# A change to a kernel

A Trainium2 kernel in raw Bass for eight cores. Each change is traced through the code before it is run; then its result is given, and at the end why.

## The inputs

From the reference program:

~~~python
kernel_name = 'mk_sandwich_d1_jaxref_2048_9138f5'
~~~

The reference program's inputs, by name, type and shape, before any split over the cores:

~~~text
L0_attn_hidden_states: float32 [4, 2048, 2048]
L0_attn_wq_a: float32 [2048, 64]
L0_attn_q_a_norm_w: float32 [64]
L0_attn_wq_b: float32 [64, 2048]
L0_attn_wkv_a: float32 [2048, 128]
L0_attn_kv_a_norm_w: float32 [64]
L0_attn_wkv_b: float32 [64, 2048]
L0_attn_wo: float32 [1024, 2048]
L0_ffn_W: float32 [2048, 2048]
L0_ffn_b: float32 [2048]
L0_ffn_lora_A: float32 [8, 16, 2048]
L0_ffn_lora_B: float32 [8, 2048, 16]
L0_ffn_gate_w: float32 [8, 2048]
L0_ffn_gate_b: float32 [8]
~~~

## The kernel

This version passes the check below. Parts that the changes do not touch are left out, as marked.

~~~python
import contextlib
import math
import numpy as np
import concourse.bass as bass
import concourse.mybir as mybir
from concourse.bass_utils import run_bass_kernel_spmd
F32 = mybir.dt.float32
BF16 = mybir.dt.bfloat16
AF = mybir.ActivationFunctionType
ALU = mybir.AluOpType
AX = mybir.AxisListType
D = 2048
SEQ = 2048
NB = 4
NH = 16
RT_F = 16
RT_O = 8
NQ = 1024
NE = 6
LAG = 3
SCALE = 128.0 ** -0.5
EPS_LN = 1e-5
EPS_RMS = 1e-6
ACT_PRJ = [9 * (rt + 1) if rt < RT_O else 9 * RT_O + 5 * (rt - RT_O + 1) for rt in range(RT_F)]
def _yarn_cos_sin(seq_len=SEQ, dim=64):
    ROPE_BASE, FACTOR = 10000.0, 40.0
    BETA_FAST, BETA_SLOW = 32.0, 1.0
    ORIG_MAX, MSCALE = 4096, 0.707
    def mscale(scale, m=1.0):
        if scale <= 1:
            return 1.0
        return 0.1 * m * math.log(scale) + 1.0
    exponents = np.arange(0, dim, 2, dtype=np.float64) / dim
    freq_extra = 1.0 / ROPE_BASE ** exponents
    freq_inter = 1.0 / (FACTOR * ROPE_BASE ** exponents)
    def corr_dim(num_rot):
        return dim * math.log(ORIG_MAX / (num_rot * 2 * math.pi)) / (2 * math.log(ROPE_BASE))
    low = max(math.floor(corr_dim(BETA_FAST)), 0)
    high = min(math.ceil(corr_dim(BETA_SLOW)), dim - 1)
# ... lines 40 to 50 left out
    sin_signed[0:32] *= -1.0
    return np.ascontiguousarray(cos), np.ascontiguousarray(sin_signed)
_PERM = np.arange(64).reshape(32, 2).T.reshape(64).copy()
_PERM_ROT = _PERM[(np.arange(64) + 32) % 64].copy()
class Ev:
    def __init__(self, st, nc, name):
        self.sem = st.enter_context(nc.semaphore(name))
        self.n = 0
    def after(self, inst):
        inst.then_inc(self.sem, 1)
        self.n += 1
        return self.n
def build_full():
    nc = bass.Bass("TRN2", target_bir_lowering=False)
    def din(name, shape):
        return nc.dram_tensor(name, shape, F32, kind="ExternalInput").ap()
    x_full = din("x_full", [SEQ, D])
    wqkva_d = din("wqkva", [D, 192])
    wqbaug_d = din("wqbaug", [64, NH * 128])
    qnw_d = din("qnw", [64, 1])
    kvnw_d = din("kvnw", [64, 1])
    wqnt_d = din("wqnt", [64, NH * 64])
    wknt_d = din("wknt", [64, NH * 64])
    wkvbv_d = din("wkvbv", [64, NH * 64])
    wo_d = din("wo", [NH * 64, D])
    wt_d = din("wt", [D, D])
    agw_d = din("agw", [D, 136])
    bcat_d = din("bcat", [128, D])
    brow_d = din("brow", [1, D])
    gateb_d = din("gateb", [128, 8])
    cosk_d = din("cosk", [64, SEQ])
    sink_d = din("sink", [64, SEQ])
    ident_d = din("ident", [128, 128])
    ones_d = din("ones1", [1, 128])
    out_d = nc.dram_tensor("out", [NQ, D], F32, kind="ExternalOutput").ap()
    xmid_d = nc.dram_tensor("xmid", [NQ, D], F32, kind="Internal").ap()
    with contextlib.ExitStack() as ST:
        E = ST.enter_context
        def sem(name):
            return E(nc.semaphore(name))
        def sb(st, name, shape, dt=BF16):
            return st.enter_context(nc.sbuf_tensor(name, shape, dt))
        ident_b = sb(ST, "ident_b", [128, 128])
        ones_b = sb(ST, "ones_b", [1, 128])
        ones_f = sb(ST, "ones_f", [65, 1], F32)
        brow_b = sb(ST, "brow_b", [1, D])
        gateb_b = sb(ST, "gateb_b", [128, 8], F32)
        qnw_b = sb(ST, "qnw_b", [64, 1], F32)
        kvnw_b = sb(ST, "kvnw_b", [64, 1], F32)
        eps_b = sb(ST, "eps_b", [128, 1], F32)
        eps_r = sb(ST, "eps_r", [128, 1], F32)
        st6b = [sb(ST, f"st6b{i}", [128, 24], F32) for i in range(2)]
        mvb = [sb(ST, f"mvb{i}", [128, 2], F32) for i in range(2)]
        rstdb = [sb(ST, f"rstdb{i}", [128, 1], F32) for i in range(2)]
        Wt_sb = [sb(ST, f"Wt{t}", [128, D]) for t in range(8)]
        wo_b = sb(ST, "wo_b", [128, 8 * D])
        woL = [sb(ST, f"woL{p}", [128, NQ]) for p in range(8)]
        ST12 = contextlib.ExitStack()
        cT = sb(ST12, "cT", [128, SEQ])
        rqT = sb(ST12, "rqT", [64, NQ])
        Vsb = [sb(ST12, f"V{rt}", [128, 1040]) for rt in range(RT_F)]
        cosk_b = sb(ST12, "cosk_b", [64, SEQ])
        sink_b = sb(ST12, "sink_b", [64, SEQ])
        wqnt_b = sb(ST12, "wqnt_b", [64, NH * 64])
        wknt_b = sb(ST12, "wknt_b", [64, NH * 64])
        wqbaug_b = sb(ST12, "wqbaug_b", [64, NH * 192])
        ST1 = contextlib.ExitStack()
        wqkva_b = sb(ST1, "wqkva_b", [128, RT_F * 192])
        wkvbv_b = sb(ST1, "wkvbv_b", [64, NH * 64])
        xtmp = [sb(ST1, f"xtmp{i}", [128, D], F32) for i in range(3)]
        lnb = [sb(ST1, f"lnb{i}", [128, D]) for i in range(2)]
        slab = [sb(ST1, f"slab{i}", [128, D]) for i in range(2)]
        prj = [sb(ST1, f"prj{i}", [128, 192]) for i in range(2)]
        sqs = [sb(ST1, f"sqs{i}", [128, 64], F32) for i in range(2)]
        st6 = [sb(ST1, f"st6{i}", [128, 24], F32) for i in range(2)]
        mv = [sb(ST1, f"mv{i}", [128, 2], F32) for i in range(2)]
        rstd = [sb(ST1, f"rstd{i}", [128, 1], F32) for i in range(6)]
        nbias = [sb(ST1, f"nbias{i}", [128, 1], F32) for i in range(2)]
        kpF = sb(ST1, "kpF", [64, SEQ])
        krx = sb(ST1, "krx", [64, SEQ])
        psP = ST1.enter_context(nc.psum_tensor("psP", [128, 1024], F32))
        psC = ST1.enter_context(nc.psum_tensor("psC", [128, 512], F32))
        psQ = ST1.enter_context(nc.psum_tensor("psQ", [128, 512], F32))
        psV = [ST1.enter_context(nc.psum_tensor(f"psV{i}", [128, 1024], F32)) for i in range(2)]
        ST1.close()
        ST2 = contextlib.ExitStack()
        QX = [sb(ST2, f"QX{i}", [128, NQ]) for i in range(2)]
        eS = [sb(ST2, f"eS{i}", [128, NQ]) for i in range(NE)]
        O_s = sb(ST2, "O_s", [65, NQ], F32)
        recT_b = sb(ST2, "recT_b", [128, 8])
        u_s = sb(ST2, "u_s", [64, 512], F32)
        t_s = sb(ST2, "t_s", [64, 512], F32)
        psS = [ST2.enter_context(nc.psum_tensor(f"psS{i}", [128, 1024], F32)) for i in range(2)]
        psO = [ST2.enter_context(nc.psum_tensor(f"psO{i}", [128, 512], F32)) for i in range(3)]
        psPr = ST2.enter_context(nc.psum_tensor("psPr", [128, 512], F32))
        ST2.close()
        ST12.close()
        xre = [sb(ST, f"xre{i}", [128, D], F32) for i in range(2)]
        lnT2 = [sb(ST, f"lnT2_{q}", [128, D]) for q in range(RT_O)]
        xaT = sb(ST, "xaT", [128, RT_O * 128])
        agw_b = sb(ST, "agw_b", [128, RT_F * 136])
        st6c = [sb(ST, f"st6c{i}", [128, 24], F32) for i in range(2)]
        mvc = [sb(ST, f"mvc{i}", [128, 2], F32) for i in range(2)]
        rstdc = [sb(ST, f"rstdc{i}", [128, 1], F32) for i in range(2)]
        nbc = [sb(ST, f"nbc{i}", [128, 1], F32) for i in range(2)]
        lg = sb(ST, "lg", [128, 8], F32)
        m1 = sb(ST, "m1", [128, 1], F32)
        m2 = sb(ST, "m2", [128, 1], F32)
        msk1 = sb(ST, "msk1", [128, 8], F32)
        msk2 = sb(ST, "msk2", [128, 8], F32)
        l2t = sb(ST, "l2t", [128, 8], F32)
        g1 = sb(ST, "g1", [128, 1], F32)
        g2 = sb(ST, "g2", [128, 1], F32)
        w8 = sb(ST, "w8", [128, 8], F32)
        e2s = sb(ST, "e2s", [128, 1], F32)
        xaw = [sb(ST, f"xaw{i}", [128, 128]) for i in range(2)]
        w128 = sb(ST, "w128", [128, 128], F32)
        for t in range(8, RT_F):
# ... lines 169 to 173 left out
        STw = contextlib.ExitStack()
        psW = [STw.enter_context(nc.psum_tensor(f"psW{i}", [128, 2048], F32)) for i in range(2)]
        STw.close()
        STt = contextlib.ExitStack()
        psT2 = [STt.enter_context(nc.psum_tensor(f"psT2{i}", [128, 1024], F32)) for i in range(2)]
        psA2 = [STt.enter_context(nc.psum_tensor(f"psA2_{i}", [128, 512], F32)) for i in range(2)]
        psXT = STt.enter_context(nc.psum_tensor("psXT", [128, 512], F32))
        STt.close()
        psF = [ST.enter_context(nc.psum_tensor(f"psF{i}", [128, 2048], F32)) for i in range(2)]
        d_small, d_rope, d_wq = sem("d_small"), sem("d_rope"), sem("d_wq")
        d_wqk, d_wkvbv, d_ident = sem("d_wqk"), sem("d_wkvbv"), sem("d_ident")
        d_rows, d_wqkva = sem("d_rows"), sem("d_wqkva")
        d_x = [sem(f"d_x{i}") for i in range(3)]
        d_wo, d_agw, d_bcat = sem("d_wo"), sem("d_agw"), sem("d_bcat")
        d_wt = [sem(f"d_wt{t}") for t in range(RT_F)]
        d_xre = [sem(f"d_xre{i}") for i in range(2)]
        d_xmid = [sem(f"d_xmid{i}") for i in range(2)]
        d_xr2 = [sem(f"d_xr2{i}") for i in range(2)]
        d_out = [sem(f"d_out{i}") for i in range(2)]
        p_eps, p_V1 = sem("p_eps"), sem("p_V1")
        v_wq, v_stat, v_nb, v_slab = sem("v_wq"), sem("v_stat"), sem("v_nb"), sem("v_slab")
        a_lnrs, a_rstd, a_ln, a_slab = sem("a_lnrs"), sem("a_rstd"), sem("a_ln"), sem("a_slab")
        t_T, t_C, t_P, t_V = sem("t_T"), sem("t_C"), sem("t_P"), sem("t_V")
        v_ct, a_V, v_rope = sem("v_ct"), sem("a_V"), sem("v_rope")
        t_wqk, v_wqk, p_one = sem("t_wqk"), sem("v_wqk"), sem("p_one")
        t_S, t_O, t_Qa, t_Qb = sem("t_S"), sem("t_O"), sem("t_Qa"), sem("t_Qb")
        t_den, t_BC, a_exp = sem("t_den"), sem("t_BC"), sem("a_exp")
        v_qa, v_qx, v_oev, v_rec, v_wol = sem("v_qa"), sem("v_qx"), sem("v_oev"), sem("v_rec"), sem("v_wol")
        t_W, v_mvb, a_rb, v_res, v_mvc, a_rc = sem("t_W"), sem("v_mvb"), sem("a_rb"), sem("v_res"), sem("v_mvc"), sem("a_rc")
        v_nbc, a_ln2 = sem("v_nbc"), sem("a_ln2")
        t_T2, a_ev, v_ev, t_A = sem("t_T2"), sem("a_ev"), sem("v_ev"), sem("t_A")
        v_e2, a_e2, v_xaw, t_XT, v_xaT = sem("v_e2"), sem("a_e2"), sem("v_xaw"), sem("t_XT"), sem("v_xaT")
        t_F, v_mvf, a_rf, v_out = sem("t_F"), sem("v_mvf"), sem("a_rf"), sem("v_out")
        vs = Ev(ST, nc, "v_self")
        as_ = Ev(ST, nc, "a_self")
        blk = E(nc.Block())
        @blk.sync
        def _sync(sp):
            for dst, src in ((qnw_b, qnw_d), (kvnw_b, kvnw_d), (gateb_b, gateb_d)):
                sp.dma_start(out=dst[:, :], in_=src[:, :]).then_inc(d_small, 16)
            for rt in range(RT_F):
                if rt >= 3:
                    sp.wait_ge(a_ln, rt - 2)
                sp.dma_start(out=xtmp[rt % 3][:, :],
                             in_=x_full[rt * 128:(rt + 1) * 128, :]).then_inc(d_x[rt % 3], 16)
            sp.wait_ge(v_wol, 2 * NH)
            for q in range(RT_O):
                if q >= 2:
                    sp.wait_ge(d_xmid[q % 2], 16 * (q // 2))
                    sp.wait_ge(a_ln2, q - 1)
                sp.dma_start(out=xre[q % 2][:, :],
                             in_=x_full[q * 128:(q + 1) * 128, :]).then_inc(d_xre[q % 2], 16)
            for q in range(RT_O):
                sp.wait_ge(d_xmid[q % 2], 16 * (q // 2 + 1))
                if q < 2:
                    sp.wait_ge(d_xmid[q % 2], 16 * (RT_O // 2))
                    sp.wait_ge(a_ln2, RT_O)
                else:
                    sp.wait_ge(d_out[q % 2], 16 * (q // 2))
                sp.dma_start(out=xre[q % 2][:, :],
                             in_=xmid_d[q * 128:(q + 1) * 128, :]).then_inc(d_xr2[q % 2], 16)
        @blk.gpsimd
        def _pool(pl):
            pl.dma_start(out=cosk_b[:, :], in_=cosk_d[:, :]).then_inc(d_rope, 16)
            pl.dma_start(out=sink_b[:, :], in_=sink_d[:, :]).then_inc(d_rope, 16)
            pl.dma_start(out=wqbaug_b[:, :].rearrange("p (h c) -> p h c", c=192)[:, :, 64:192],
                         in_=wqbaug_d.rearrange("p (h c) -> p h c", c=128)).then_inc(d_wq, 16)
            pl.dma_start(out=wqnt_b[:, :], in_=wqnt_d[:, :]).then_inc(d_wqk, 16)
            pl.dma_start(out=wknt_b[:, :], in_=wknt_d[:, :]).then_inc(d_wqk, 16)
            pl.dma_start(out=wkvbv_b[:, :], in_=wkvbv_d[:, :]).then_inc(d_wkvbv, 16)
            pl.memset(eps_b[:, :], EPS_LN).then_inc(p_eps, 1)
            pl.memset(eps_r[:, :], EPS_RMS).then_inc(p_eps, 1)
            pl.memset(ones_f[:, :], 1.0).then_inc(p_one, 1)
            pl.dma_start(out=ident_b[:, :], in_=ident_d[:, :]).then_inc(d_ident, 16)
            pl.dma_start(out=ones_b[:, :], in_=ones_d[:, :]).then_inc(d_rows, 16)
            pl.dma_start(out=brow_b[:, :], in_=brow_d[:, :]).then_inc(d_rows, 16)
            pl.dma_start(out=wqkva_b[:, :].rearrange("p (t c) -> p t c", c=192),
                         in_=wqkva_d.rearrange("(t p) c -> p t c", p=128)).then_inc(d_wqkva, 16)
            for rt in range(RT_F):
                pl.memset(Vsb[rt][:, :], 1.0).then_inc(p_V1, 1)
            pl.wait_ge(v_rope, 1)
            pl.dma_start(out=wo_b[:, :].rearrange("p (t c) -> p t c", c=D),
                         in_=wo_d.rearrange("(t p) c -> p t c", p=128)).then_inc(d_wo, 16)
            for t in range(8):
                pl.dma_start(out=Wt_sb[t][:, :],
                             in_=wt_d[t * 128:(t + 1) * 128, :]).then_inc(d_wt[t], 16)
            pl.wait_ge(v_wol, 2 * NH)
            for t in range(8, RT_F):
                pl.dma_start(out=Wt_sb[t][:, :],
                             in_=wt_d[t * 128:(t + 1) * 128, :]).then_inc(d_wt[t], 16)
            pl.dma_start(out=agw_b[:, :].rearrange("p (t c) -> p t c", c=136),
                         in_=agw_d.rearrange("(t p) c -> p t c", p=128)).then_inc(d_agw, 16)
            for q in range(RT_O):
                pl.wait_ge(v_res, q + 1)
                pl.dma_start(out=xmid_d[q * 128:(q + 1) * 128, :],
                             in_=xre[q % 2][:, :]).then_inc(d_xmid[q % 2], 16)
            pl.wait_ge(t_T2, 4 * RT_O)
            pl.dma_start(out=bcat_b[:, :], in_=bcat_d[:, :]).then_inc(d_bcat, 16)
            for q in range(RT_O):
                pl.wait_ge(v_out, q + 1)
                pl.dma_start(out=out_d[q * 128:(q + 1) * 128, :],
                             in_=xre[q % 2][:, :]).then_inc(d_out[q % 2], 16)
            pl.wait_ge(d_out[0], 16 * (RT_O // 2))
            pl.wait_ge(d_out[1], 16 * (RT_O // 2))
        @blk.tensor
        def _tensor(te):
# ... lines 280 to 294 left out
            def project(rt):
# ... lines 296 to 298 left out
                for g in range(4):
                    if g % 2 == 0:
                        te.wait_ge(a_slab, 2 * rt + g // 2 + 1)
                    else:
                        te.wait_ge(v_slab, 2 * rt + g // 2 + 1)
                    for t in range(g * 4, (g + 1) * 4):
# ... lines 305 to 308 left out
            def flip(rt):
                i2 = rt % 2
                te.wait_ge(as_.sem, ACT_PRJ[rt])
                if rt >= 1:
                    te.wait_ge(v_ct, rt)
                mm = te.matmul(psQ[:, 0:128], prj[i2][:, 0:128], ident_b[:, :], start=True, stop=True)
                if rt < RT_O:
                    mm = te.matmul(psQ[0:64, 128:256], prj[i2][:, 128:192], ident_b[:, :],
                                   start=True, stop=True)
                mm.then_inc(t_P, 1)
            def values(rt):
                pv = psV[rt % 2]
                te.wait_ge(v_ct, rt + 1)
                if rt >= 2:
                    te.wait_ge(a_V, rt - 1)
                te.matmul(pv[:, 0:512], cT[0:64, rt * 128:(rt + 1) * 128], wkvbv_b[:, 0:512],
                          start=True, stop=True)
                te.matmul(pv[:, 512:1024], cT[0:64, rt * 128:(rt + 1) * 128], wkvbv_b[:, 512:1024],
                          start=True, stop=True).then_inc(t_V, 1)
            def merge_qk():
                te.wait_ge(d_wqk, 32)
                for h in range(NH):
                    mm = te.matmul(psV[0][0:64, h * 64:(h + 1) * 64], wqnt_b[:, h * 64:(h + 1) * 64],
                                   wknt_b[:, h * 64:(h + 1) * 64], start=True, stop=True)
                mm.then_inc(t_wqk, 1)
            te.wait_ge(d_ident, 16)
            for rt in range(RT_F):
                transposes(rt)
                if rt == 0:
                    merge_qk()
                if rt == 1:
                    te.wait_ge(d_wqkva, 16)
                if rt >= 1:
                    project(rt - 1)
                if rt >= 2:
                    flip(rt - 2)
                if rt == 3:
                    te.wait_ge(d_wkvbv, 16)
                    te.wait_ge(v_wqk, 1)
                if rt >= 3:
                    values(rt - 3)
            project(RT_F - 1)
            flip(RT_F - 2)
            values(RT_F - 3)
            flip(RT_F - 1)
            values(RT_F - 2)
            values(RT_F - 1)
            def query_a(h, c):
                mm = te.matmul(psPr[:, :], wqbaug_b[:, h * 192:h * 192 + 128],
                               rqT[:, c * 512:(c + 1) * 512], start=True, stop=True)
                if c == 1:
                    mm._wait_ge(v_qx, 2 * h + 1)
                elif h == 1:
                    mm._wait_ge(v_qx, 2)
                elif h >= 3:
                    mm._wait_ge(v_wol, 2 * (h - 2))
                elif h == 2:
                    mm._wait_ge(v_qx, 4)
                mm.then_inc(t_Qa, 1)
            def query_b(h, c):
                te.matmul(psPr[0:64, :], wqbaug_b[:, h * 192 + 128:h * 192 + 192],
                          rqT[:, c * 512:(c + 1) * 512], start=True,
                          stop=True).then_inc(t_Qb, 1)._wait_ge(v_qa, 2 * h + c + 1)
            def den_flip(h):
                te.wait_ge(v_oev, 2 * h + 2)
                if h + 2 < NH:
                    te.wait_ge(v_qx, 2 * (h + 2) + 2)
                else:
                    te.wait_ge(v_wol, 2 * h)
                for c in range(8):
                    mm = te.matmul(psPr[:, c:c + 1], O_s[64:65, c * 128:(c + 1) * 128],
                                   ones_f[64:65, 0:1], start=True, stop=True)
                mm.then_inc(t_den, 1)
            def rec_spread(h, half):
                if half == 0:
                    te.wait_ge(v_rec, h + 1)
                else:
                    te.wait_ge(v_wol, 2 * h + 1)
                for c in range(4):
                    mm = te.matmul(psPr[0:64, c * 128:(c + 1) * 128],
                                   bass.AP(recT_b, 4 * half + c, [[8, 128], [0, 64]]),
                                   ident_b[:, :], start=True, stop=True)
                mm.then_inc(t_BC, 1)
            def scores(g):
                h, kt = divmod(g, RT_F)
                if kt == 0:
                    te.wait_ge(v_qx, 2 * h + 2)
                for c in range(2):
                    mm = te.matmul(psS[g % 2][:, c * 512:(c + 1) * 512],
                                   cT[:, kt * 128:(kt + 1) * 128],
                                   QX[h % 2][:, c * 512:(c + 1) * 512], start=True, stop=True)
                    if c == 0 and g >= 2:
                        mm._wait_ge(a_exp, g - 1)
                mm.then_inc(t_S, 1)
            def attend(g):
                h, kt = divmod(g, RT_F)
                for c in range(2):
                    i = 2 * h + c
                    mm = te.matmul(psO[i % 3][0:65, :], Vsb[kt][:, h * 65:(h + 1) * 65],
                                   eS[g % NE][:, c * 512:(c + 1) * 512], start=(kt == 0),
                                   stop=(kt == RT_F - 1), skip_group_check=True)
                    if kt == 0 and i >= 3:
                        mm._wait_ge(v_oev, i - 2)
                    if kt == RT_F - 1:
                        mm.then_inc(t_O, 1)
            te.wait_ge(v_wq, 1)
            te.wait_ge(p_one, 1)
            te.wait_ge(d_rows, 32)
            te.wait_ge(v_rope, 1)
            te.wait_ge(a_V, RT_F)
            query_a(0, 0)
            query_b(0, 0)
            query_a(0, 1)
            query_b(0, 1)
            for g in range(NH * RT_F):
                h, kt = divmod(g, RT_F)
                scores(g)
                if g >= LAG:
                    attend(g - LAG)
                if h + 1 < NH:
                    if kt == 0:
                        query_a(h + 1, 0)
                    if kt == 2:
                        query_b(h + 1, 0)
                    if kt == 5:
                        query_a(h + 1, 1)
                    if kt == 7:
                        query_b(h + 1, 1)
                if h > 0:
                    if kt == 9:
                        den_flip(h - 1)
                    if kt == 10:
                        rec_spread(h - 1, 0)
                    if kt == 12:
                        rec_spread(h - 1, 1)
            te.wait_ge(a_exp, NH * RT_F)
            for g in range(NH * RT_F - LAG, NH * RT_F):
                attend(g)
            den_flip(NH - 1)
            rec_spread(NH - 1, 0)
            rec_spread(NH - 1, 1)
            te.wait_ge(v_wol, 2 * NH)
            te.wait_ge(d_wo, 16)
            for q in range(RT_O):
                if q >= 2:
                    te.wait_ge(v_res, q - 1)
                for p in range(8):
                    for c in range(4):
                        mm = te.matmul(psW[q % 2][:, c * 512:(c + 1) * 512],
                                       woL[p][:, q * 128:(q + 1) * 128],
                                       wo_b[:, p * D + c * 512:p * D + (c + 1) * 512],
                                       start=(p == 0), stop=(p == 7), skip_group_check=True)
                mm.then_inc(t_W, 1)
            def flip2(q, bi):
                te.wait_ge(a_ln2, q + 1)
                if q >= 1:
                    if bi % 2 == 0:
                        te.wait_ge(a_ev, 2 * (q - 1) + bi // 2 + 1)
                    else:
                        te.wait_ge(v_ev, 2 * (q - 1) + bi // 2 + 1)
                for t in range(4):
                    tt = bi * 4 + t
# ... lines 471 to 475 left out
            def gate(q):
                if q >= 2:
                    te.wait_ge(v_xaw, q - 1)
                for g in range(4):
                    if g % 2 == 0:
                        te.wait_ge(a_ev, 2 * q + g // 2 + 1)
                    else:
                        te.wait_ge(v_ev, 2 * q + g // 2 + 1)
                    for t in range(g * 4, (g + 1) * 4):
# ... lines 485 to 488 left out
            def flip_xa(q):
                te.wait_ge(v_xaw, q + 1)
                if q >= 1:
                    te.wait_ge(v_xaT, q)
                te.matmul(psXT[:, 0:128], xaw[q % 2][:, :], ident_b[:, :], start=True,
                          stop=True).then_inc(t_XT, 1)
# ... lines 495 to 536 left out
        def _scalar(ac):
# ... lines 538 to 550 left out
            def slab_out(rt, bi):
                i2 = rt % 2
                ac.wait_ge(t_T, 4 * rt + bi + 1)
                if rt >= 2:
                    ac.wait_ge(t_C, rt - 1)
                ac.activation(slab[i2][:, bi * 512:(bi + 1) * 512],
                              psP[:, 0:512], AF.Identity).then_inc(a_slab, 1)
            def rms(dst, col, src, i2):
                n = as_.after(ac.activation(sqs[i2][:, :], src, AF.Square,
                                            accum_out=rstd[col][:, 0:1]))
                ac.wait_ge(as_.sem, n)
                n = as_.after(ac.activation(rstd[col][:, :], rstd[col][:, :], AF.Ln,
                                            scale=1.0 / 64.0, bias=eps_r[:, 0:1]))
                ac.wait_ge(as_.sem, n)
                n = as_.after(ac.activation(rstd[col][:, :], rstd[col][:, :], AF.Exp, scale=-0.5))
                ac.wait_ge(as_.sem, n)
                return as_.after(ac.activation(dst, src, AF.Identity, scale=rstd[col][:, 0:1]))
            def norms(rt):
                i2 = rt % 2
                ac.wait_ge(t_C, rt + 1)
                if rt >= 2:
                    ac.wait_ge(t_P, rt - 1)
                rms(prj[i2][:, 0:64], 2 + i2, psC[:, 0:64], i2)
                n = as_.after(ac.activation(prj[i2][:, 64:128], psC[:, 64:128], AF.Identity))
                if rt < RT_O:
                    n = rms(prj[i2][:, 128:192], 4 + i2, psC[:, 128:192], i2)
                assert n == ACT_PRJ[rt]
            def values_out(rt):
                ac.wait_ge(t_V, rt + 1)
                ac.activation(Vsb[rt][:, :].rearrange("p (h c) -> p h c", c=65)[:, :, 0:64],
                              psV[rt % 2][:, 0:1024].rearrange("p (h c) -> p h c", c=64),
                              AF.Identity).then_inc(a_V, 1)
# ... lines 583 to 599 left out
            for g in range(NH * RT_F):
                ac.activation(eS[g % NE][:, :], psS[g % 2][:, :], AF.Exp,
                              scale=SCALE).then_inc(a_exp, 1)._wait_ge(t_S, g + 1)
            for q in range(RT_O):
                qb = q % 2
# ... lines 605 to 615 left out
                ac.activation(ln2b[q][:, :], xre[qb][:, :], AF.Identity, bias=nbc[qb][:, 0:1],
                              scale=rstdc[qb][:, 0:1]).then_inc(a_ln2, 1)
            def flip2_out(q, bi):
                ac.wait_ge(t_T2, 4 * q + bi + 1)
                half = bi // 2
                ac.activation(lnT2[q][:, bi * 512:(bi + 1) * 512],
                              psT2[0][:, half * 512:(half + 1) * 512], AF.Identity).then_inc(a_ev, 1)
            def gate_exp(q):
                ac.wait_ge(v_e2, q + 1)
                ac.activation(e2s[:, :], e2s[:, :], AF.Exp).then_inc(a_e2, 1)
            for q in range(RT_O):
                flip2_out(q, 0)
                flip2_out(q, 2)
                if q >= 1:
                    gate_exp(q - 1)
            gate_exp(RT_O - 1)
            for q in range(RT_O):
                qb = q % 2
                ac.wait_ge(v_mvf, q + 1)
                n = as_.after(ac.activation(rstdb[qb][:, :], mvb[qb][:, 1:2], AF.Ln,
                                            bias=eps_b[:, 0:1]))
                ac.wait_ge(as_.sem, n)
                ac.activation(rstdb[qb][:, :], rstdb[qb][:, :], AF.Exp, scale=-0.5).then_inc(a_rf, 1)
        @blk.vector
        def _vector(ve):
            ve.wait_ge(d_wq, 16)
            ve.wait_ge(d_small, 48)
            wq3 = wqbaug_b[:, :].rearrange("p (h c) -> p h c", c=192)
            ve.tensor_scalar(wq3[:, :, 64:192], wq3[:, :, 64:192], qnw_b[:, 0:1], None,
                             ALU.mult).then_inc(v_wq, 1)
            def ln_stats(rt):
                i2 = rt % 2
                ve.wait_ge(d_x[rt % 3], 16 * (rt // 3 + 1))
                for i in range(4):
                    n = vs.after(ve.bn_stats(st6[i2][:, i * 6:(i + 1) * 6],
                                             xtmp[rt % 3][:, i * 512:(i + 1) * 512]))
                ve.wait_ge(vs.sem, n)
                if rt >= 2:
                    ve.wait_ge(a_lnrs, rt - 1)
                ve.bn_aggr(mv[i2][:, :], st6[i2][:, :]).then_inc(v_stat, 1)
            def ln_bias(rt):
                i2 = rt % 2
                ve.wait_ge(a_rstd, rt + 1)
                if rt >= 2:
                    ve.wait_ge(a_ln, rt - 1)
                ve.scalar_tensor_tensor(nbias[i2][:, :], mv[i2][:, 0:1], -1.0, rstd[i2][:, :],
                                        ALU.mult, ALU.mult).then_inc(v_nb, 1)
            def slab_out(rt, bi):
                i2 = rt % 2
                ve.wait_ge(t_T, 4 * rt + bi + 1)
                if rt >= 2:
                    ve.wait_ge(t_C, rt - 1)
                ve.tensor_copy(slab[i2][:, bi * 512:(bi + 1) * 512],
                               psP[:, 512:1024]).then_inc(v_slab, 1)
            def latents(rt):
                ve.wait_ge(t_P, rt + 1)
                cols = slice(rt * 128, (rt + 1) * 128)
                if rt < RT_O:
                    ve.tensor_copy(rqT[:, cols], psQ[0:64, 128:256])
                ve.tensor_copy(kpF[:, cols], psQ[64:128, 0:128])
                ve.tensor_scalar(cT[0:64, cols], psQ[0:64, 0:128], kvnw_b[:, 0:1], None,
                                 ALU.mult).then_inc(v_ct, 1)
            ln_stats(0)
            ln_bias(0)
            for rt in range(RT_F):
                if rt + 1 < RT_F:
                    ln_stats(rt + 1)
                if rt == 2:
                    ve.wait_ge(t_wqk, 1)
                    ve.tensor_scalar(wq3[:, :, 0:64],
                                     psV[0][0:64, :].rearrange("p (h c) -> p h c", c=64),
                                     qnw_b[:, 0:1], None, ALU.mult).then_inc(v_wqk, 1)
                slab_out(rt, 1)
                slab_out(rt, 3)
                if rt + 1 < RT_F:
                    ln_bias(rt + 1)
                if rt >= 2:
                    latents(rt - 2)
            latents(RT_F - 2)
            latents(RT_F - 1)
            ve.wait_ge(v_ct, RT_F)
            ve.wait_ge(d_rope, 32)
            ve.tensor_copy(krx[0:32, :], kpF[32:64, :])
            n = vs.after(ve.tensor_copy(krx[32:64, :], kpF[0:32, :]))
            ve.wait_ge(vs.sem, n)
            ve.tensor_tensor(krx[:, :], krx[:, :], sink_b[:, :], ALU.mult)
            n = vs.after(ve.tensor_tensor(kpF[:, :], kpF[:, :], cosk_b[:, :], ALU.mult))
            ve.wait_ge(vs.sem, n)
            ve.wait_ge(t_V, RT_F)
            ve.tensor_tensor(cT[64:128, :], kpF[:, :], krx[:, :], ALU.add).then_inc(v_rope, 1)
            def query_a(h, c):
                cols = slice(c * 512, (c + 1) * 512)
                ve.wait_ge(t_Qa, 2 * h + c + 1)
                if h >= 2 and c == 0:
                    ve.wait_ge(t_S, (h - 1) * RT_F)
                ve.tensor_copy(QX[h % 2][0:64, cols], psPr[0:64, :])
                ve.tensor_tensor(u_s[:, :], psPr[64:128, :], cosk_b[:, cols],
                                 ALU.mult).then_inc(v_qa, 1)
            def query_b(h, c):
                cols = slice(c * 512, (c + 1) * 512)
                ve.wait_ge(t_Qb, 2 * h + c + 1)
                n = vs.after(ve.tensor_tensor(t_s[:, :], psPr[0:64, :], sink_b[:, cols], ALU.mult))
                ve.wait_ge(vs.sem, n)
                ve.tensor_tensor(QX[h % 2][64:128, cols], u_s[:, :], t_s[:, :],
                                 ALU.add).then_inc(v_qx, 1)
            def heads_evict(h, c):
                i = 2 * h + c
                ve.wait_ge(t_O, i + 1)
                if h >= 1:
                    ve.wait_ge(v_wol, 2 * (h - 1) + c + 1)
                ve.tensor_copy(O_s[:, c * 512:(c + 1) * 512],
                               psO[i % 3][0:65, :]).then_inc(v_oev, 1)
            def inverse(h):
                ve.wait_ge(t_den, h + 1)
                with nc.allow_low_precision(reason="1/denom stored bf16 for the broadcast matmul"):
                    ve.reciprocal(recT_b[:, :], psPr[:, 0:8]).then_inc(v_rec, 1)
            def heads_out(h, c):
                p, ph = h // 2, h % 2
                cols = slice(c * 512, (c + 1) * 512)
                ve.wait_ge(v_oev, 2 * h + 2)
                ve.wait_ge(t_BC, 2 * h + c + 1)
                ve.tensor_tensor(woL[p][ph * 64:(ph + 1) * 64, cols], O_s[0:64, cols],
                                 psPr[0:64, :], ALU.mult).then_inc(v_wol, 1)
            query_a(0, 0)
            query_b(0, 0)
            query_a(0, 1)
            query_b(0, 1)
            for h in range(NH):
                if h + 1 < NH:
                    query_a(h + 1, 0)
                if h > 0:
                    heads_evict(h - 1, 0)
                    heads_evict(h - 1, 1)
                if h + 1 < NH:
                    query_b(h + 1, 0)
                    query_a(h + 1, 1)
                    query_b(h + 1, 1)
                if h > 0:
                    inverse(h - 1)
                    heads_out(h - 1, 0)
                    heads_out(h - 1, 1)
            heads_evict(NH - 1, 0)
            heads_evict(NH - 1, 1)
            inverse(NH - 1)
            heads_out(NH - 1, 0)
            heads_out(NH - 1, 1)
            for q in range(RT_O):
                qb = q % 2
# ... lines 764 to 771 left out
                n = vs.after(ve.tensor_scalar(psW[qb][:, :], psW[qb][:, :], mvb[qb][:, 0:1],
                                              rstdb[qb][:, 0:1], ALU.subtract, op1=ALU.mult))
                ve.wait_ge(vs.sem, n)
                ve.wait_ge(d_xre[qb], 16 * (q // 2 + 1))
# ... lines 776 to 784 left out
                ve.scalar_tensor_tensor(nbc[qb][:, :], mvc[qb][:, 0:1], -1.0, rstdc[qb][:, :],
                                        ALU.mult, ALU.mult).then_inc(v_nbc, 1)
            def flip2_out(q, bi):
                ve.wait_ge(t_T2, 4 * q + bi + 1)
                half = bi // 2
                ve.tensor_copy(lnT2[q][:, bi * 512:(bi + 1) * 512],
                               psT2[1][:, half * 512:(half + 1) * 512]).then_inc(v_ev, 1)
            def gate_a(q):
                ve.wait_ge(t_A, q + 1)
                n = vs.after(ve.tensor_tensor(lg[:, :], psA2[q % 2][:, 128:136], gateb_b[:, :],
                                              ALU.add))
                ve.wait_ge(vs.sem, n)
            def gate_m1(q):
                n = vs.after(ve.reduce_max(m1[:, :], lg[:, :], axis=AX.X))
                ve.wait_ge(vs.sem, n)
            def gate_l2(q):
                n = vs.after(ve.tensor_scalar(msk1[:, :], lg[:, :], m1[:, 0:1], None, ALU.is_ge))
                ve.wait_ge(vs.sem, n)
                n = vs.after(ve.scalar_tensor_tensor(l2t[:, :], msk1[:, :], -1e9, lg[:, :], ALU.mult,
                                                     ALU.add))
                ve.wait_ge(vs.sem, n)
            def gate_w(q):
# ... lines 807 to 812 left out
                ve.wait_ge(vs.sem, n)
                n = vs.after(ve.reciprocal(g1[:, :], g1[:, :]))
                ve.wait_ge(vs.sem, n)
                ve.tensor_tensor(g2[:, :], e2s[:, :], g1[:, :], ALU.mult)
                n = vs.after(ve.tensor_scalar(w8[:, :], msk1[:, :], g1[:, 0:1], None, ALU.mult))
                ve.wait_ge(vs.sem, n)
                n = vs.after(ve.scalar_tensor_tensor(w8[:, :], msk2[:, :], g2[:, 0:1], w8[:, :],
                                                     ALU.mult, ALU.add))
                ve.wait_ge(vs.sem, n)
                n = vs.after(ve.tensor_copy(w128[:, :].rearrange("p (a b) -> p a b", a=8),
# ... lines 823 to 826 left out
                ve.tensor_tensor(xaw[q % 2][:, :], psA2[q % 2][:, 0:128], w128[:, :],
                                 ALU.mult).then_inc(v_xaw, 1)
            def xa_out(q):
                ve.wait_ge(t_XT, q + 1)
                ve.tensor_copy(xaT[:, q * 128:(q + 1) * 128], psXT[:, 0:128]).then_inc(v_xaT, 1)
# ... lines 832 to 850 left out
            for q in range(RT_O):
# ... lines 852 to 860 left out
                n = vs.after(ve.tensor_scalar(psF[qb][:, :], psF[qb][:, :], mvb[qb][:, 0:1],
                                              rstdb[qb][:, 0:1], ALU.subtract, op1=ALU.mult))
                ve.wait_ge(vs.sem, n)
                ve.wait_ge(d_xr2[qb], 16 * (q // 2 + 1))
                ve.tensor_tensor(xre[qb][:, :], xre[qb][:, :], psF[qb][:, :],
                                 ALU.add).then_inc(v_out, 1)
    return nc
def make_in_maps(ins):
    hs = np.ascontiguousarray(np.asarray(ins["L0_attn_hidden_states"], dtype=np.float32))
# ... lines 870 to 876 left out
    W = np.asarray(ins["L0_ffn_W"], dtype=np.float32)
# ... lines 878 to 911 left out
    for c in range(8):
        b, half = c // 2, c % 2
        order = np.arange(SEQ) if half == 0 else np.r_[NQ:SEQ, 0:NQ]
        m = dict(shared)
        m["x_full"] = np.ascontiguousarray(hs[b][order])
        m["cosk"] = np.ascontiguousarray(cosk[:, order])
        m["sink"] = np.ascontiguousarray(sink[:, order])
        in_maps.append(m)
    return in_maps
def kernel(**ins):
    in_maps = make_in_maps(ins)
    nc = build_full()
    res = run_bass_kernel_spmd(nc, in_maps, core_ids=list(range(8)))
    out = np.empty((NB, SEQ, D), np.float32)
    for c in range(8):
        b, half = c // 2, c % 2
        out[b, half * NQ:(half + 1) * NQ, :] = np.asarray(res.results[c]["out"])
    return out
~~~

## The check

Each version is built for the chip and then run in the instruction-level simulator with its race detector on. The run must end, and the outputs must be finite and agree with the reference within bounds. A version can fail by a data race, a semaphore race, a deadlock, NaN or inf, wrong values, a read of memory that it has not written, or a refusal by the build. The simulator fills memory that was never written with NaN and refuses most reads of bytes that still belong to an earlier tile. The race detector takes semaphore waits and drains, with what follows from them, as order. Queue order serves between TensorE's matmuls and transposes, except in the row-tile case below; on another engine it does not order a compute instruction's write after an earlier compute instruction's read, whatever the distance. It also counts as data races, when nothing orders them, two engines on one PSUM bank and 32-partition quadrant, reads included; two matmuls from different row tiles of one tiling mode into one bank and quadrant; and two Pool instructions in which different Q7 cores both read or both write the same 16 partitions, the cores being counted from each operand's start partition. A wait on an engine's compute instruction covers its earlier compute instructions. Most reads of SBUF or PSUM bytes last written under another tensor's name are refused, padding included.

## Change 1, to the kernel above

~~~diff
--- before.py
+++ after.py
@@ -82,6 +82,7 @@
     sink_d = din("sink", [64, SEQ])
     ident_d = din("ident", [128, 128])
     ones_d = din("ones1", [1, 128])
+    rec_d = nc.dram_tensor("rec_scr", [NH, NQ], F32, kind="Internal").ap()
     out_d = nc.dram_tensor("out", [NQ, D], F32, kind="ExternalOutput").ap()
     xmid_d = nc.dram_tensor("xmid", [NQ, D], F32, kind="Internal").ap()
     with contextlib.ExitStack() as ST:
@@ -107,13 +108,13 @@
         woL = [sb(ST, f"woL{p}", [128, NQ]) for p in range(8)]
         ST12 = contextlib.ExitStack()
         cT = sb(ST12, "cT", [128, SEQ])
-        rqT = sb(ST12, "rqT", [64, NQ])
+        rqT = sb(ST12, "rqT", [128, NQ])
         Vsb = [sb(ST12, f"V{rt}", [128, 1040]) for rt in range(RT_F)]
         cosk_b = sb(ST12, "cosk_b", [64, SEQ])
         sink_b = sb(ST12, "sink_b", [64, SEQ])
         wqnt_b = sb(ST12, "wqnt_b", [64, NH * 64])
         wknt_b = sb(ST12, "wknt_b", [64, NH * 64])
-        wqbaug_b = sb(ST12, "wqbaug_b", [64, NH * 192])
+        wqbaug_b = sb(ST12, "wqbaug_b", [128, NH * 192 + 64])
         ST1 = contextlib.ExitStack()
         wqkva_b = sb(ST1, "wqkva_b", [128, RT_F * 192])
         wkvbv_b = sb(ST1, "wkvbv_b", [64, NH * 64])
@@ -138,6 +139,9 @@
         eS = [sb(ST2, f"eS{i}", [128, NQ]) for i in range(NE)]
         O_s = sb(ST2, "O_s", [65, NQ], F32)
         recT_b = sb(ST2, "recT_b", [128, 8])
+        den8 = [sb(ST2, f"den8{i}", [128, 8], F32) for i in range(2)]
+        rec8 = [sb(ST2, f"rec8{i}", [128, 8], F32) for i in range(2)]
+        R_b = sb(ST2, "R_b", [64, NQ], F32)
         u_s = sb(ST2, "u_s", [64, 512], F32)
         t_s = sb(ST2, "t_s", [64, 512], F32)
         psS = [ST2.enter_context(nc.psum_tensor(f"psS{i}", [128, 1024], F32)) for i in range(2)]
@@ -198,6 +202,7 @@
         t_wqk, v_wqk, p_one = sem("t_wqk"), sem("v_wqk"), sem("p_one")
         t_S, t_O, t_Qa, t_Qb = sem("t_S"), sem("t_O"), sem("t_Qa"), sem("t_Qb")
         t_den, t_BC, a_exp = sem("t_den"), sem("t_BC"), sem("a_exp")
+        d_den, d_rec, d_R = sem("d_den"), sem("d_rec"), sem("d_R")
         v_qa, v_qx, v_oev, v_rec, v_wol = sem("v_qa"), sem("v_qx"), sem("v_oev"), sem("v_rec"), sem("v_wol")
         t_W, v_mvb, a_rb, v_res, v_mvc, a_rc = sem("t_W"), sem("v_mvb"), sem("a_rb"), sem("v_res"), sem("v_mvc"), sem("a_rc")
         v_nbc, a_ln2 = sem("v_nbc"), sem("a_ln2")
@@ -216,6 +221,18 @@
                     sp.wait_ge(a_ln, rt - 2)
                 sp.dma_start(out=xtmp[rt % 3][:, :],
                              in_=x_full[rt * 128:(rt + 1) * 128, :]).then_inc(d_x[rt % 3], 16)
+            for h in range(NH - 1):
+                sp.wait_ge(v_oev, 2 * h + 2)
+                sp.dma_start(out=den8[h % 2][:, :],
+                             in_=O_s[64:65, :].rearrange("a (p c) -> a p c", c=8)).then_inc(d_den, 16)
+                sp.wait_ge(v_rec, h + 1)
+                sp.dma_start(out=rec_d[h, :].rearrange("(p c) -> p c", c=8),
+                             in_=rec8[h % 2][:, :]).then_inc(d_rec, 16)
+                sp.wait_ge(d_rec, 16 * (h + 1))
+                if h >= 1:
+                    sp.wait_ge(v_wol, 2 * h)
+                sp.dma_start(out=R_b[:, :],
+                             in_=rec_d[h:h + 1, :].broadcast_to([64, NQ])).then_inc(d_R, 16)
             sp.wait_ge(v_wol, 2 * NH)
             for q in range(RT_O):
                 if q >= 2:
@@ -236,7 +253,7 @@
         def _pool(pl):
             pl.dma_start(out=cosk_b[:, :], in_=cosk_d[:, :]).then_inc(d_rope, 16)
             pl.dma_start(out=sink_b[:, :], in_=sink_d[:, :]).then_inc(d_rope, 16)
-            pl.dma_start(out=wqbaug_b[:, :].rearrange("p (h c) -> p h c", c=192)[:, :, 64:192],
+            pl.dma_start(out=wqbaug_b[0:64, 0:NH * 192].rearrange("p (h c) -> p h c", c=192)[:, :, 64:192],
                          in_=wqbaug_d.rearrange("p (h c) -> p h c", c=128)).then_inc(d_wq, 16)
             pl.dma_start(out=wqnt_b[:, :], in_=wqnt_d[:, :]).then_inc(d_wqk, 16)
             pl.dma_start(out=wknt_b[:, :], in_=wknt_d[:, :]).then_inc(d_wqk, 16)
@@ -244,6 +261,13 @@
             pl.memset(eps_b[:, :], EPS_LN).then_inc(p_eps, 1)
             pl.memset(eps_r[:, :], EPS_RMS).then_inc(p_eps, 1)
             pl.memset(ones_f[:, :], 1.0).then_inc(p_one, 1)
+            pl.wait_ge(p_one, 1)
+            pl.memset(rqT[64:128, :], 0.0).then_inc(p_one, 1)
+            pl.wait_ge(p_one, 2)
+            pl.memset(wqbaug_b[64:128, :], 0.0).then_inc(p_one, 1)
+            pl.wait_ge(p_one, 3)
+            pl.memset(wqbaug_b[0:64, NH * 192:], 0.0).then_inc(p_one, 1)
+            pl.wait_ge(p_one, 4)
             pl.dma_start(out=ident_b[:, :], in_=ident_d[:, :]).then_inc(d_ident, 16)
             pl.dma_start(out=ones_b[:, :], in_=ones_d[:, :]).then_inc(d_rows, 16)
             pl.dma_start(out=brow_b[:, :], in_=brow_d[:, :]).then_inc(d_rows, 16)
@@ -358,32 +382,24 @@
                                rqT[:, c * 512:(c + 1) * 512], start=True, stop=True)
                 if c == 1:
                     mm._wait_ge(v_qx, 2 * h + 1)
-                elif h == 1:
-                    mm._wait_ge(v_qx, 2)
-                elif h >= 3:
-                    mm._wait_ge(v_wol, 2 * (h - 2))
-                elif h == 2:
-                    mm._wait_ge(v_qx, 4)
+                elif h >= 1:
+                    mm._wait_ge(v_qx, 2 * h)
                 mm.then_inc(t_Qa, 1)
             def query_b(h, c):
-                te.matmul(psPr[0:64, :], wqbaug_b[:, h * 192 + 128:h * 192 + 192],
+                te.matmul(psPr[:, :], wqbaug_b[:, h * 192 + 128:h * 192 + 256],
                           rqT[:, c * 512:(c + 1) * 512], start=True,
                           stop=True).then_inc(t_Qb, 1)._wait_ge(v_qa, 2 * h + c + 1)
             def den_flip(h):
                 te.wait_ge(v_oev, 2 * h + 2)
-                if h + 2 < NH:
-                    te.wait_ge(v_qx, 2 * (h + 2) + 2)
-                else:
-                    te.wait_ge(v_wol, 2 * h)
                 for c in range(8):
                     mm = te.matmul(psPr[:, c:c + 1], O_s[64:65, c * 128:(c + 1) * 128],
                                    ones_f[64:65, 0:1], start=True, stop=True)
                 mm.then_inc(t_den, 1)
             def rec_spread(h, half):
                 if half == 0:
-                    te.wait_ge(v_rec, h + 1)
+                    te.wait_ge(v_rec, NH)
                 else:
-                    te.wait_ge(v_wol, 2 * h + 1)
+                    te.wait_ge(v_wol, 2 * NH - 1)
                 for c in range(4):
                     mm = te.matmul(psPr[0:64, c * 128:(c + 1) * 128],
                                    bass.AP(recT_b, 4 * half + c, [[8, 128], [0, 64]]),
@@ -412,7 +428,7 @@
                     if kt == RT_F - 1:
                         mm.then_inc(t_O, 1)
             te.wait_ge(v_wq, 1)
-            te.wait_ge(p_one, 1)
+            te.wait_ge(p_one, 4)
             te.wait_ge(d_rows, 32)
             te.wait_ge(v_rope, 1)
             te.wait_ge(a_V, RT_F)
@@ -434,13 +450,6 @@
                         query_a(h + 1, 1)
                     if kt == 7:
                         query_b(h + 1, 1)
-                if h > 0:
-                    if kt == 9:
-                        den_flip(h - 1)
-                    if kt == 10:
-                        rec_spread(h - 1, 0)
-                    if kt == 12:
-                        rec_spread(h - 1, 1)
             te.wait_ge(a_exp, NH * RT_F)
             for g in range(NH * RT_F - LAG, NH * RT_F):
                 attend(g)
@@ -640,7 +649,7 @@
         def _vector(ve):
             ve.wait_ge(d_wq, 16)
             ve.wait_ge(d_small, 48)
-            wq3 = wqbaug_b[:, :].rearrange("p (h c) -> p h c", c=192)
+            wq3 = wqbaug_b[0:64, 0:NH * 192].rearrange("p (h c) -> p h c", c=192)
             ve.tensor_scalar(wq3[:, :, 64:192], wq3[:, :, 64:192], qnw_b[:, 0:1], None,
                              ALU.mult).then_inc(v_wq, 1)
             def ln_stats(rt):
@@ -671,7 +680,7 @@
                 ve.wait_ge(t_P, rt + 1)
                 cols = slice(rt * 128, (rt + 1) * 128)
                 if rt < RT_O:
-                    ve.tensor_copy(rqT[:, cols], psQ[0:64, 128:256])
+                    ve.tensor_copy(rqT[0:64, cols], psQ[0:64, 128:256])
                 ve.tensor_copy(kpF[:, cols], psQ[64:128, 0:128])
                 ve.tensor_scalar(cT[0:64, cols], psQ[0:64, 0:128], kvnw_b[:, 0:1], None,
                                  ALU.mult).then_inc(v_ct, 1)
@@ -726,14 +735,23 @@
                 ve.tensor_copy(O_s[:, c * 512:(c + 1) * 512],
                                psO[i % 3][0:65, :]).then_inc(v_oev, 1)
             def inverse(h):
-                ve.wait_ge(t_den, h + 1)
+                if h + 1 < NH:
+                    ve.wait_ge(d_den, 16 * (h + 1))
+                    ve.reciprocal(rec8[h % 2][:, :], den8[h % 2][:, :]).then_inc(v_rec, 1)
+                    return
+                ve.wait_ge(t_den, 1)
                 with nc.allow_low_precision(reason="1/denom stored bf16 for the broadcast matmul"):
                     ve.reciprocal(recT_b[:, :], psPr[:, 0:8]).then_inc(v_rec, 1)
             def heads_out(h, c):
                 p, ph = h // 2, h % 2
                 cols = slice(c * 512, (c + 1) * 512)
                 ve.wait_ge(v_oev, 2 * h + 2)
-                ve.wait_ge(t_BC, 2 * h + c + 1)
+                if h + 1 < NH:
+                    ve.wait_ge(d_R, 16 * (h + 1))
+                    ve.tensor_tensor(woL[p][ph * 64:(ph + 1) * 64, cols], O_s[0:64, cols],
+                                     R_b[:, cols], ALU.mult).then_inc(v_wol, 1)
+                    return
+                ve.wait_ge(t_BC, c + 1)
                 ve.tensor_tensor(woL[p][ph * 64:(ph + 1) * 64, cols], O_s[0:64, cols],
                                  psPr[0:64, :], ALU.mult).then_inc(v_wol, 1)
             query_a(0, 0)
~~~

### Trace

1. Hunks in order.
- New DRAM scratch `rec_d` [16, 1024] F32.
- `rqT` grows from 64 to 128 partitions. `wqbaug_b` becomes [128, 3136].
- New ST2 tensors: `den8` x2, `rec8` x2 ([128, 8] F32) and `R_b` [64, 1024] F32.
- New semaphores `d_den`, `d_rec`, `d_R`.
- The sync queue gains a loop over heads 0..14 with three DMAs per head.
- Pool: the wq DMA is narrowed to rows 0:64, and three zero memsets raise `p_one` to 4.
- TensorE: `query_a` waits change, `query_b` becomes 128 columns wide, `den_flip` loses its psPr wait, the per-head flips and spreads go, and `p_one` is awaited at 4.
- VectorE: `wq3` and the `rqT` copy are narrowed. `inverse` and `heads_out` use `den8`/`rec8`/`R_b` for h < 15 and the old path for h = 15.

2. Space. ST before ST12 is 4876 + 32768 + 32768 + 16384 = 86796 bytes. ST12 is 51712 + 6272 = 57984. ST1 is about 58864. The sum is 203644 of about 208 KiB usable. ST2 grows by 64 + 64 + 4096 to about 28.8 KB and stays under ST1, so that sum moves by 128 bytes.

3. ST2 reuses ST1 bytes. Could a DMA write `den8` or `R_b` while phase 1 still reads there? The first is issued after `sp.wait_ge(v_oev, 2)`. That follows t_O, which follows TensorE's waits on `v_rope` and `a_V` 16, and those close phase 1 on VectorE and ScalarE. Every new tensor is also written under its own name before it is read.

4. Zero padding. `query_a(h)` reads columns 192h..192h+128 over 128 partitions. `query_b(15)` reads 3008..3136, which ends exactly at the buffer's width. For h < 15 the extra 64 columns are head h+1's merged columns, written under `v_wqk` (TensorE waits for it at rt 3). For h = 15 they are `wqbaug_b[0:64, NH * 192:]`, set to zero. Rows 64:128 of both operands are zero, so the sums in rows 0:64 are unchanged. `te.wait_ge(p_one, 4)` precedes the first query, so no NaN enters.

5. Pool memsets. The `ones_f` memset covers partitions 0..64 and the `rqT` one starts at 64, so different Q7 cores write partition group 64..79. `pl.wait_ge(p_one, 1)` stands between them, and waits for 2, 3 and 4 follow the others, the last before the `Vsb` memsets. The Trainium skill requires such a wait, since consecutive Pool instructions are no barrier between cores. All increments of `p_one` come from Pool in that chain, so each threshold has one meaning.

6. psPr (bank 7) after the removed waits. `query_a(h, 0)` now waits `v_qx` 2h. The `query_b` evictions number 2h+c+1, so 2h is head h-1, c = 1, the last psPr reader now that heads 0..14 no longer flip or spread. h = 1 waits 2, h = 8 waits 16, h = 15 waits 30. `query_a(h, 1)` waits 2h+1. `query_b` now writes quadrants 2 and 3 as well, where VectorE reads `psPr[64:128]` for `u_s`. That read carries `v_qa`, for which `query_b` waits, so no bank conflict arises.

7. `u_s` and `t_s` rewrites. VectorE's `query_a(h+1, 0)` waits t_Qa 2h+3, whose matmul waited `v_qx` 2h+2, covering the earlier read of both buffers. The path through `v_wol` is not needed.

8. Sync loop, h = 0. `v_oev` 2, DMA of O_s row 64 to `den8[0]`; VectorE waits `d_den` 16, writes `rec8[0]`, `v_rec` 1; the sync queue stores to `rec_d[0]`, waits `d_rec` 16, then loads `R_b`; `heads_out` waits `d_R` 16. The DRAM write and read are separated by the full semaphore count, as the DMA rules demand. Layout: `den8[p, c]` is element 8p+c and the store uses the same split, so `R_b` columns are query order.

9. Reuse at h = 1, 7, 14. `R_b` is reloaded after `v_wol` 2h, both halves of head h-1. `den8[h % 2]` is refilled after `v_rec` of the earlier head. `rec8[h % 2]` is rewritten after VectorE passed `d_R` of head h-2, which follows `d_rec`. Does `heads_evict(h+1)` overwrite O_s row 64 under the DMA? VectorE already waited `d_den` 16(h+1) in `inverse(h)`. Each DMA semaphore has only one transfer in flight.

10. Deadlock. In VectorE's trip h = 1: `query_a(2,0)`, evictions of head 0 (t_O 2 from attend(15), issued at g = 18), queries of head 2, then `inverse(0)`, which needs only the sync queue. TensorE at kt = 2 issues attend(15) before `query_b(2, 0)`, which needs `v_qa` from a VectorE step ahead of the eviction. At g = 35 attend(32) with i = 5 waits `v_oev` 3; VectorE may be late through DMA latency, but `heads_evict(1,0)` needs only t_O 3 and `v_wol` 1. Slower, no cycle. The sync queue reaches the loop after its x loads, which no head gates.

11. Last head. TensorE has passed `v_qx` 32 in `scores`, so `den_flip(15)` writes psPr after its last reader, across row tiles too. t_den becomes 1 and `inverse(15)` waits 1. `v_rec` reaches 16 = NH, then `rec_spread` half 0; `heads_out(15,0)` waits t_BC 1; half 1 waits `v_wol` 31. Both DMA heads and the last add to `v_wol` 32, so the later phases start. Phase-3 writes wait that 32, after all readers of ST2.

12. Operand legality. `heads_out` reads `O_s[0:64]` and `R_b`, both from partition 0, so the two SBUF inputs share a start quadrant. The den DMA source is one partition with later steps inside its row, legal on the SBUF side. Its view is [1, 128, 8] against a [128, 8] destination, equal at 1024 elements. Whether the builder insists on identical shapes is not printed, and the Trainium skill does not say. The broadcast source may repeat.

13. Hidden parts (`project`, `transposes`, `_scalar` middle) use none of the changed names in the printed lines. Weighing: no unordered pair, cycle or unwritten read was found. The riskiest new access is the den DMA reading O_s row 64 before the next eviction, closed by `ve.wait_ge(d_den, 16 * (h + 1))`. The residual doubt is the builder's view of the den DMA shapes. A pass is forecast.

Verdict before the run: it passes the check (chance of passing: 76 in 100).

### Result

The version passed the check. It also gave the right result on a Trainium2 chip.

## Why change 1 passed

A near version failed with a data race:

~~~text
RaceCondition: Serialization hazard (Pool instruction with Q7 core 4 writing SBUF partitions 64-79 then Pool instruction with Q7 core 0 writing SBUF partitions 64-79): the earlier instruction is Pool instruction #13 and engine Pool is only synchronized with Pool instructions through #4 when the current instruction issues; two Q7 cores both reading, or both writing, the same 16 SBUF partitions at the same time can corrupt data and hang the Pool engine (seen on trn2 hardware). Make the Pool engine wait for the earlier instruction's completion before it issues the current one.
Earlier instruction:
[cut]
~~~

From that version to this one:

~~~diff
--- before.py
+++ after.py
@@ -83,5 +83,5 @@
     ident_d = din("ident", [128, 128])
     ones_d = din("ones1", [1, 128])
-    rec_d = nc.dram_tensor("rec_scr", [NH, NQ], F32).ap()
+    rec_d = nc.dram_tensor("rec_scr", [NH, NQ], F32, kind="Internal").ap()
     out_d = nc.dram_tensor("out", [NQ, D], F32, kind="ExternalOutput").ap()
     xmid_d = nc.dram_tensor("xmid", [NQ, D], F32, kind="Internal").ap()
@@ -262,7 +262,11 @@
             pl.memset(eps_r[:, :], EPS_RMS).then_inc(p_eps, 1)
             pl.memset(ones_f[:, :], 1.0).then_inc(p_one, 1)
+            pl.wait_ge(p_one, 1)
             pl.memset(rqT[64:128, :], 0.0).then_inc(p_one, 1)
+            pl.wait_ge(p_one, 2)
             pl.memset(wqbaug_b[64:128, :], 0.0).then_inc(p_one, 1)
+            pl.wait_ge(p_one, 3)
             pl.memset(wqbaug_b[0:64, NH * 192:], 0.0).then_inc(p_one, 1)
+            pl.wait_ge(p_one, 4)
             pl.dma_start(out=ident_b[:, :], in_=ident_d[:, :]).then_inc(d_ident, 16)
             pl.dma_start(out=ones_b[:, :], in_=ones_d[:, :]).then_inc(d_rows, 16)
~~~

The easiest place to break was the Pool queue. `pl.memset(ones_f[:, :], 1.0)` starts at partition 0 and has 65 partitions, so its last partition, 64, falls to Q7 core 4. The added `pl.memset(rqT[64:128, :], 0.0)` starts at partition 64, so its core 0 writes partitions 64-79. The buffers share no byte, yet two cores write one 16-partition group.

The deciding rule is in the check and the message: the Pool engine must wait for the earlier instruction's completion. The GPSIMD page supplies the background that consecutive Pool instructions are no barrier between cores.

The near version lacked the four `p_one` waits; the other line that differs, the `kind` of `rec_d`, touches no Pool memset. Its message, core 4 then core 0 on 64-79, fits `ones_f` then `rqT`. The memsets of `eps_b` and `eps_r` also start at 0 and put core 4 on that group, and the part of the message shown gives only "#13" and names no buffer. `pl.wait_ge(p_one, 1)` closes every one of these pairs, since a wait on an engine's compute instruction covers its earlier compute instructions.

The later `Vsb` memsets start at 0, so their core 4 meets the earlier core 0 on the same group in reverse; the waits for 3 and 4 precede them. A version with only some of these waits was not run. In the kernel before the change, all printed Pool memsets start at partition 0, so each group kept one core.

Elsewhere `ve.wait_ge(d_den, 16 * (h + 1))` keeps the next eviction off `O_s` row 64 until the DMA has read it.

The trace in hindsight. Step 5 decided it: it paired the `ones_f` and `rqT` memsets on partitions 64..79 and closed the pair with `pl.wait_ge(p_one, 1)`, the line whose group of waits the near version lacked. Recounted: 203644 bytes in step 2, columns 3008..3136 in step 4, `v_qx` 2h in step 6, `v_oev` 3 for i = 5 in step 10, and `v_wol` 31 and 32 in step 11 all agree with the code. On step 5, the Trainium skill's GPSIMD page asks for the wait where a Pool instruction reads what another core wrote, while the rule for two writes stands in the check and the message. Step 5 also passed over `eps_b` and `eps_r`, which the same wait covers. Step 13 rested on left-out lines. Step 12 left open whether the builder takes the [1, 128, 8] source for a [128, 8] destination; the pass settles that it does, and the chip's right result covers the run as well.

To carry over. When a Pool memset that starts at a partition other than 0 is added beside Pool memsets that start at 0, count the Q7 cores from each operand's start and look for a completion wait between any two that put different cores on the same 16 partitions, even where the buffers differ.
